# A change to a kernel

A Trainium2 kernel in raw Bass. Each change is traced through the code before it is run; then its result is given, and at the end why.

## The inputs

From the reference program:

~~~python
kernel_name = 'mk_xattn_ffn_d1_seqx_r2_36c7b2'
~~~

The reference program's inputs, by name, type and shape:

~~~text
x: float32 [32, 100, 512]
ctx_1024: float32 [32, 722, 512]
L0_xattn_WQ: float32 [512, 512]
L0_xattn_WK: float32 [512, 512]
L0_xattn_WV: float32 [512, 512]
L0_xattn_Wfc: float32 [512, 512]
L0_xattn_bfc: float32 [512]
L0_ffn_gate_w: float32 [16, 512]
L0_ffn_Wg: float32 [16, 1024, 512]
L0_ffn_Wu: float32 [16, 1024, 512]
L0_ffn_Wd: float32 [16, 512, 1024]
L0_ffn_Ws_g: float32 [1024, 512]
L0_ffn_Ws_u: float32 [1024, 512]
L0_ffn_Ws_d: float32 [512, 1024]
~~~

## The kernel

This version passes the check below. Parts that the changes do not touch are left out, as marked.

~~~python
from contextlib import ExitStack
import numpy as np
import concourse.bass as bass
from concourse import mybir
P = 128
B, SQ, D = 32, 100, 512
NH = 16
DK = D // NH
KC = D // P
HC = P // DK
TOK = B * SQ
GB = 4
GT = GB * SQ
NG = B // GB
# ... lines 15 to 33 left out
ds = bass.ds
def ge(eng, sem, value):
    if not isinstance(value, int) or value > 0:
        eng.wait_ge(sem, value)
def ge_apart(eng, passed, sem, value):
    ge(eng, sem, value)
    if not isinstance(value, int):
        eng.sem_inc(passed, 1)
class Halves:
    def __init__(self, ctx, nc, name, shape):
        self.hi = ctx.enter_context(nc.sbuf_tensor(name + "_hi", shape, f32r))
        self.lo = ctx.enter_context(nc.sbuf_tensor(name + "_lo", shape, f32r))
def product(nc, out, lhs, rhs, li, ri, first, last):
    nc.tensor.matmul(out, lhs.hi[li], rhs.hi[ri], start=first, stop=False)
    nc.tensor.matmul(out, lhs.hi[li], rhs.lo[ri], start=False, stop=False)
    return nc.tensor.matmul(out, lhs.lo[li], rhs.hi[ri], start=False, stop=last)
def low_part(eng, lo, whole, hi):
    return eng.tensor_tensor(lo, whole, hi.bitcast(f32), ALU.subtract)
def attention(nc, t, logits):
    ctx = ExitStack()
    with ctx:
        def sb(name, shape, dt=f32):
            return ctx.enter_context(nc.sbuf_tensor(name, shape, dt))
        def sem(name):
            return ctx.enter_context(nc.semaphore(name))
        w = {m: Halves(ctx, nc, "w" + m, [P, KC, D]) for m in "kqvo"}
        xin = sb("xin", [SQ, GB, D])
        xn = sb("xn", [SQ, D])
        xT = Halves(ctx, nc, "xT", [P, KC, GT])
        craw = sb("craw", [P, KC, GT])
        cT = Halves(ctx, nc, "cT", [P, KC, GT])
        qT = Halves(ctx, nc, "qT", [P, KC, GT])
        kT = Halves(ctx, nc, "kT", [P, KC, GT])
        kbd = Halves(ctx, nc, "kbd", [P, KC, HC * SQ])
        v = [Halves(ctx, nc, f"v{i}", [SQ, D]) for i in range(2)]
        probs = sb("probs", [P, 2, NH * SQ])
        pT = Halves(ctx, nc, "pT", [SQ, KC, HC * SQ])
        yT = Halves(ctx, nc, "yT", [P, KC, SQ])
        xres = sb("xres", [SQ, D])
        x2 = sb("x2", [SQ, 2, D])
        xn2 = sb("xn2", [SQ, D])
        x2T = Halves(ctx, nc, "x2T", [P, KC, GT])
        gate = Halves(ctx, nc, "gate", [P, KC, E])
        gate_raw = sb("gate_raw", [P, KC, E])
        lgT = sb("lgT", [E, GT])
        ident = sb("ident", [P, P])
        own = sb("own", [P, HC])
# ... lines 81 to 85 left out
        mv2 = sb("mv2", [SQ, 2, 2])
# ... lines 87 to 89 left out
        A = ctx.enter_context(nc.psum_tensor("psA", [P, KC, 512], f32))
# ... lines 91 to 102 left out
        x_in = [sem(f"x_in{i}") for i in range(GB)]
# ... lines 104 to 114 left out
        PV_full, y_hi, y_lo = sem("PV_full"), sem("y_hi"), sem("y_lo")
        O_full, biased, x2_done = sem("O_full"), sem("biased"), sem("x2_done")
        ln2_stats, ln2_mv, ln2_eps, ln2_rstd, xn2_done = (sem(s) for s in
            ("ln2_stats", "ln2_mv", "ln2_eps", "ln2_rstd", "xn2_done"))
        x2t_full, x2T_hi, x2T_lo = sem("x2t_full"), sem("x2T_hi_s"), sem("x2T_lo_s")
        LG_full, lgT_done, LGt_full, lg_done = (sem(s) for s in
            ("LG_full", "lgT_done", "LGt_full", "lg_done"))
        x2_out = [sem(f"x2_out{i}") for i in range(2)]
        xn2_out = sem("xn2_out")
        x2T_out = sem("x2T_out")
        def stage(j):
            third = probs[:, :, :].rearrange("p i n -> p (i n)")[:, ds(j % WB * 2 * D, 2 * D)]
            return third.rearrange("p (k n) -> p k n", k=2)
        def part(m, j):
            return m[:, 2 * (j % 2):2 * (j % 2) + 2, :]
        def has(n):
            return not isinstance(n, int) or 0 <= n < B
        def has_next(g, b):
            return b == GB - 1 and not (isinstance(g, int) and g >= NG - 1)
        def uses_before(g, b):
            return 2 * KC * (min(g + 1, NG) if isinstance(g, int) else g + 1) + KC * (GB * g + b - 1)
        def uses_p(g, b, c):
            return uses_before(g, b) + (c + 2 if c >= 2 and has_next(g, b) else c) + 1
        def uses_kq(g, i):
            return uses_before(g, GB - 1) + (2, 3, 6, 7, 8, 9, 10, 11)[i] + 1
        def uses_kq_of(g, i):
            return i + 1 if isinstance(g, int) and g == 0 else uses_kq(g - 1, i)
        HH = NH // 2
        def groups(eng, step):
            for b in range(GB):
                step(0, b)
            with eng.Fori(1, NG - 2) as g:
                for b in range(GB):
                    step(g, b)
            for g in (NG - 2, NG - 1):
                for b in range(GB):
                    step(g, b)
            for b in range(3):
                step(NG, b)
        dve_passed, pool_passed, pe_passed = sem("dve_passed"), sem("pool_passed"), sem("pe_passed")
        block = ctx.enter_context(nc.Block())
        @block.sync
        def _(sp):
            def load_x(m, slot):
                sp.dma_start(xin[:, slot, :], t.x[ds(m * SQ, SQ), :]).then_inc(x_in[slot], 16)
            def load_w(j):
                src = t.w["kqvo"[j // 2]].rearrange("(k p) n -> p k n", p=P)
                sp.dma_start(stage(j), part(src, j)).then_inc(w_in[j % WB], 16)
            def load_ctx(g):
                sp.dma_start(craw[:, :, :], t.ctxT.rearrange("(k p) n -> p k n", p=P)
                             [:, :, ds(g * GT, GT)]).then_inc(ctx_in, 16)
            load_x(0, 0)
            load_ctx(0)
            load_w(0)
            load_w(1)
            for m in range(1, GB):
                load_x(m, m)
            for j in range(2, WS):
                ge(sp, w_lo, j - WB + 1)
                load_w(j)
                if j == WB:
                    sp.wait_ge(xn_done, 1)
                    load_x(4, 0)
            sp.dma_start(mask[:, :], t.mask).then_inc(consts_in, 16)
            sp.dma_start(bias[:, :], t.bfc.partition_broadcast(SQ)).then_inc(consts_in, 16)
            sp.dma_start(gate_raw[:, :, :], t.gateT.rearrange("(k p) n -> p k n", p=P)).then_inc(gate_in, 16)
            sp.wait_ge(ctx_lo, GB)
            load_ctx(1)
            for m in range(5, 8):
                sp.wait_ge(xn_done, m - 3)
                load_x(m, m % GB)
            def step(g, b):
                n = g * GB + b
                if b == 3 and not (isinstance(g, int) and g >= NG - 2):
                    sp.wait_ge(ctx_lo, n + 5)
                    load_ctx(g + 2)
                if has(n + 8) and not (isinstance(g, int) and g >= NG - 2):
                    ge(sp, xn_done, n + 5)
                    load_x(n + 8, b)
# ... lines 194 to 201 stand in the diff
                if b == 2 and has(n - 6):
                    sp.wait_ge(x2T_lo, n - 2)
                    for side, dst in ((x2T.hi, t.x2T_hi), (x2T.lo, t.x2T_lo)):
                        sp.dma_start(dst[:, :, ds((g - 1) * GT, GT)], side[:, :, :].bitcast(f32)).then_inc(x2T_out, 16)
            groups(sp, step)
            for i in range(2):
                sp.wait_ge(x2_out[i], 16 * B // 2)
            sp.wait_ge(xn2_out, 16 * B)
            sp.wait_ge(x2T_out, 32 * NG)
        @block.gpsimd
        def _(pool):
            pool.memset(ident[:, :], 0.0).then_inc(setup, 1)
            pool.memset(half[:, :], -0.5).then_inc(setup, 1)
            pool.wait_ge(setup, 2)
            pool.affine_select(out=ident[:, :], in_=ident[:, :], compare_op=ALU.not_equal, fill=1.0,
                               base=0, pattern=[[-1, P]], channel_multiplier=1).then_inc(setup, 1)
            def rstd(mv, slot, stat, eps_done, done, count):
                ge_apart(pool, pool_passed, stat, count)
                var = mv[:, slot, 1:2]
                pool.tensor_scalar(var, var, EPS, None, ALU.add).then_inc(eps_done, 1)
                pool.wait_ge(eps_done, count)
                pool.tensor_tensor(var, var, half[:, :], ALU.pow).then_inc(done, 1)
            def ctx_split(m, b):
                pool.wait_ge(ctx_hi, m + 1)
                s = slice(b * SQ, (b + 1) * SQ)
                low_part(nc.gpsimd, cT.lo[:, :, s], craw[:, :, s], cT.hi[:, :, s]).then_inc(ctx_lo, 1)
            def kbd_split(n, b):
                ge(pool, S_full, n)
                pool.tensor_tensor(kbd.lo[:, :, :].rearrange("p c (j k) -> p c j k", j=HC),
                                   kT.lo[:, :, b * SQ:(b + 1) * SQ].bitcast(f32).unsqueeze(2)
                                   .broadcast_to([P, KC, HC, SQ]),
                                   own[:, :].unsqueeze(1).unsqueeze(3).broadcast_to([P, KC, HC, SQ]),
                                   ALU.mult).then_inc(kbd_lo, 1)
            rstd(mv1, 0, ln1_mv, ln1_eps, ln1_rstd, 1)
            pool.memset(kbd.hi[:, :, :].bitcast(f32), 0.0).then_inc(setup, 1)
            pool.memset(own[:, :], 0.0).then_inc(setup, 1)
            pool.wait_ge(setup, 5)
            pool.affine_select(out=own[:, :], in_=own[:, :], compare_op=ALU.is_ge, fill=1.0, base=-DK,
                               pattern=[[-DK, HC]], channel_multiplier=1).then_inc(setup, 1)
            pool.wait_ge(setup, 6)
            pool.affine_select(out=own[:, :], in_=own[:, :], compare_op=ALU.is_ge, fill=0.0, base=0,
                               pattern=[[-DK, HC]], channel_multiplier=1).then_inc(setup, 1)
            for b in range(GB):
                if b < 2:
                    ctx_split(b, b)
                rstd(mv1, (b + 1) % 2, ln1_mv, ln1_eps, ln1_rstd, b + 2)
            pool.wait_ge(setup, 7)
            pool.wait_ge(B_dve, KC)
            kbd_split(0, 0)
            def normalise(n, b, half):
                heads = slice(half * HH, (half + 1) * HH)
                scores = probs[0:SQ, b % 2, :].rearrange("p (h k) -> p h k", h=NH)[:, heads, :]
                pool.wait_ge(inverted, 2 * n + half + 1)
                pool.tensor_tensor(scores, scores, total[:, b % 2, heads].unsqueeze(2).broadcast_to([SQ, HH, SQ]),
                                   ALU.mult).then_inc(normed, 1)
            def step(g, b):
                n = g * GB + b
# ... lines 259 to 266 left out
                if has(n) and b < GB - 1:
                    kbd_split(n + 1, b + 1)
                if has_next(g, b):
# ... lines 270 to 275 left out
                if has(n - 2):
                    rstd(mv2, b % 2, ln2_mv, ln2_eps, ln2_rstd, n - 1)
# ... lines 278 to 283 left out
        def _(act):
            def copy(out, in_):
                return nc.scalar.activation(out, in_, ACT.Copy)
            def w_split(j):
                act.wait_ge(w_in[j % WB], 16 * (j // WB + 1))
                copy(part(w["kqvo"[j // 2]].hi, j), stage(j)).then_inc(w_hi, 1)
            def xT_split(m, b):
                act.wait_ge(xt_full, m + 1)
                copy(xT.hi[:, :, b * SQ:(b + 1) * SQ], C[:, 0:KC * SQ].rearrange("p (k n) -> p k n", k=KC))\
                    .then_inc(xT_hi, 1)
            def ctx_split(m, b, g):
                if b == 0:
                    act.wait_ge(ctx_in, 16 * (g + 1))
                s = slice(b * SQ, (b + 1) * SQ)
                copy(cT.hi[:, :, s], craw[:, :, s]).then_inc(ctx_hi, 1)
            def kbd_split(n, b):
                for j in range(HC):
                    q = slice(DK * j, DK * (j + 1))
                    last = copy(kbd.hi[q, :, j * SQ:(j + 1) * SQ], kT.hi[q, :, b * SQ:(b + 1) * SQ].bitcast(f32))
                last.then_inc(kbd_hi, 1)
            for b in range(GB):
                ctx_split(b, b, 0)
            for b in range(GB):
                w_split(2 * b)
                w_split(2 * b + 1)
                xT_split(b, b)
            act.wait_ge(gate_in, 16)
            copy(gate.hi[:, :, :], gate_raw[:, :, :]).then_inc(gate_hi, 1)
            act.wait_ge(setup, 5)
            def kq_hi(i, use):
                act.wait_ge(B_full, use)
                copy((kT if i < KC else qT).hi[:, i % KC, :], Bk[i % 2][:, 0:GT]).then_inc(B_act, 1)
            def v_split(b, n):
                act.wait_ge(V_full, n + 1)
                ge(act, PV_full, n - 1)
                copy(v[b % 2].hi[:, :], Dk[0:SQ, :]).then_inc(v_hi, 1)
# ... lines 320 to 325 left out
            def exponentials(n, b, c):
                if c % 2 == 0:
                    act.wait_ge(shift_done, 2 * n + c // 2 + 1)
                for h in range(c * HC, (c + 1) * HC):
                    scores = probs[0:SQ, b % 2, h * SQ:(h + 1) * SQ]
                    last = nc.scalar.activation(scores, scores, ACT.Exp, bias=peak[:, b % 2, h:h + 1], scale=DK ** -0.5,
# ... lines 332 to 334 left out
            def p_hi(g, b, c):
                act.wait_ge(B_full, uses_p(g, b, c))
                copy(pT.hi[:, c, :], Bk[c % 2][0:SQ, 0:HC * SQ]).then_inc(B_act, 1)
            def x2T_split(g, b, n):
                act.wait_ge(x2t_full, n - 2)
                o = (b + 1) % GB
                if o == 0 and not (isinstance(g, int) and g == 0):
                    ge(act, x2T_out, 32 * g)
                copy(x2T.hi[:, :, o * SQ:(o + 1) * SQ],
                     C[:, 0:KC * SQ].rearrange("p (k n) -> p k n", k=KC)).then_inc(x2T_hi, 1)
            def logits_turned_in(g):
                act.wait_ge(LG_full, g)
                copy(lgT[:, :], C[0:E, 0:GT]).then_inc(lgT_done, 1)
            def logits_out(g):
                act.wait_ge(LGt_full, g)
                copy(logits[:, ds((g - 1) * GB * E, GB * E)], C[0:SQ, 0:GB * E]).then_inc(lg_done, 1)
            def step(g, b):
                n = g * GB + b
                if has(n + 4) and b == 3:
                    ctx_split(n + 4, b, g + 1)
                if has(n - 1):
                    ge(act, PV_full, n - 1)
                    for c in (0, 1):
                        p_hi(g, b, c)
                if has(n) and b < GB - 1:
                    act.wait_ge(S_full, n + 1)
                    kbd_split(n + 1, b + 1)
                if has(n - 7) and b == 3:
                    logits_turned_in(g)
                if not has_next(g, b) and has(n - 1):
                    for c in (2, 3):
                        p_hi(g, b, c)
                if has(n):
                    exponentials(n, b, 0)
                if has_next(g, b):
                    kq_hi(0, uses_kq(g, 0))
                if has(n - 7) and b == 3:
                    logits_out(g)
                if has_next(g, b):
                    kq_hi(1, uses_kq(g, 1))
                if has(n + 4) and b == 3:
                    xT_split(n + 4, b)
                if has_next(g, b):
                    for c in (2, 3):
                        p_hi(g, b, c)
                    exponentials(n, b, 1)
                    for i in (2, 3):
# ... lines 382 to 395 stand in the diff
                    for i in (4, 5):
                        kq_hi(i, uses_kq(g, i))
                if has(n - 3) and b == 3:
                    x2T_split(g, b, n)
                if has(n):
                    exponentials(n, b, 2)
                if has(n + 1):
                    v_split(b + 1, n + 1)
                if has_next(g, b):
                    for i in (6, 7):
                        kq_hi(i, uses_kq(g, i))
                if has(n - 3) and b < 3:
                    x2T_split(g, b, n)
                if has(n + 4) and b < 3:
                    ctx_split(n + 4, b, g + 1)
                if has(n):
                    exponentials(n, b, 3)
                if isinstance(g, int) and g == NG and b == 2:
                    logits_turned_in(g)
                    logits_out(g)
            groups(act, step)
        @block.vector
        def _(dve):
            def w_split(j):
                dve.wait_ge(w_hi, j + 1)
                low_part(nc.vector, part(w["kqvo"[j // 2]].lo, j), stage(j), part(w["kqvo"[j // 2]].hi, j)).then_inc(w_lo, 1)
            def ln1_first(m, slot, g_loads):
                ge(dve, ln1_mv, m)
                dve.wait_ge(x_in[slot], 16 * g_loads)
                nc.vector.bn_stats(stats1[:, 0, :], xin[:, slot, :]).then_inc(ln1_stats, 1)
                ge(dve, xn_done, m - 1)
                ge_apart(dve, dve_passed, ln1_stats, m + 1)
                nc.vector.bn_aggr(mv1[:, slot % 2, :], stats1[:, 0, :]).then_inc(ln1_mv, 1)
            def ln1_second(m, slot):
                dve.wait_ge(ln1_rstd, m + 1)
                ge(dve, xt_full, m)
                nc.vector.tensor_scalar(xn[:, :], xin[:, slot, :], mv1[:, slot % 2, 0:1],
                                        mv1[:, slot % 2, 1:2], ALU.subtract, ALU.mult).then_inc(xn_done, 1)
            def xT_split(m, b):
                dve.wait_ge(xT_hi, m + 1)
                s = slice(b * SQ, (b + 1) * SQ)
                low_part(nc.vector, xT.lo[:, :, s], C[:, 0:KC * SQ].rearrange("p (k n) -> p k n", k=KC),
                         xT.hi[:, :, s]).then_inc(xT_lo, 1)
            ln1_first(0, 0, 1)
            ln1_second(0, 0)
            for b in (2, 3):
                dve.wait_ge(ctx_hi, b + 1)
                s = slice(b * SQ, (b + 1) * SQ)
                low_part(nc.vector, cT.lo[:, :, s], craw[:, :, s], cT.hi[:, :, s]).then_inc(ctx_lo, 1)
            for b in range(GB):
                w_split(2 * b)
# ... lines 447 to 453 stand in the diff
            def kq_lo(i, use):
                side = kT if i < KC else qT
                dve.wait_ge(B_act, use)
                low_part(nc.vector, side.lo[:, i % KC, :], Bk[i % 2][:, 0:GT], side.hi[:, i % KC, :]).then_inc(B_dve, 1)
            def v_split(b, n):
                dve.wait_ge(v_hi, n + 1)
                low_part(nc.vector, v[b % 2].lo[:, :], Dk[0:SQ, :], v[b % 2].hi[:, :]).then_inc(v_lo, 1)
            for i in range(2 * KC):
                kq_lo(i, i + 1)
            v_split(0, 0)
            def halves(n, b, half):
                heads = slice(half * HH, (half + 1) * HH)
                scores = probs[0:SQ, b % 2, :].rearrange("p (h k) -> p h k", h=NH)[:, heads, :]
                return scores, peak[:, b % 2, heads]
            def masks(g, n, b, half):
                scores, _ = halves(n, b, half)
                chunks = slice(half * KC // 2, (half + 1) * KC // 2)
                if half == 0:
                    dve.wait_ge(S_full, n + 1)
                    if not (isinstance(g, int) and g == 0 and b < 2):
                        dve.wait_ge(B_full, uses_p(g, b - 1, 3) if b else uses_p(g - 1, 3, 3))
                nc.vector.tensor_tensor(
                    scores.rearrange("p (c j) k -> p c j k", j=HC),
                    A[0:SQ, chunks, 0:HC * SQ].rearrange("p c (j k) -> p c j k", j=HC),
                    mask[:, :].unsqueeze(1).unsqueeze(1).broadcast_to([SQ, KC // 2, HC, SQ]),
                    ALU.add).then_inc(masked, 1)
            def peaks(n, b, half):
                scores, top = halves(n, b, half)
                dve.wait_ge(masked, 2 * n + half + 1)
                nc.vector.tensor_reduce(top, scores, AX.X, ALU.max).then_inc(peaked, 1)
                dve.wait_ge(peaked, 2 * n + half + 1)
                nc.vector.tensor_scalar(top, top, -DK ** -0.5, None, ALU.mult).then_inc(shift_done, 1)
            def invert(n, b, half):
                heads = slice(half * HH, (half + 1) * HH)
                dve.wait_ge(exped, 2 * n + half + 1)
                nc.vector.reciprocal(total[:, b % 2, heads], total[:, b % 2, heads]).then_inc(inverted, 1)
            def p_lo(g, b, c):
                dve.wait_ge(B_act, uses_p(g, b, c))
                low_part(nc.vector, pT.lo[:, c, :], Bk[c % 2][0:SQ, 0:HC * SQ], pT.hi[:, c, :]).then_inc(B_dve, 1)
            def x2T_split(b, n):
                dve.wait_ge(x2T_hi, n - 2)
                o = (b + 1) % GB
                low_part(nc.vector, x2T.lo[:, :, o * SQ:(o + 1) * SQ],
                         C[:, 0:KC * SQ].rearrange("p (k n) -> p k n", k=KC),
                         x2T.hi[:, :, o * SQ:(o + 1) * SQ]).then_inc(x2T_lo, 1)
            def residual(g, b, n):
                dve.wait_ge(O_full, n - 1)
                dve.wait_ge(biased, n - 1)
                stored = g * 2 + b // 2 - 1
                ge(dve, x2_out[b % 2], 16 * stored)
                nc.vector.tensor_tensor(x2[:, b % 2, :], Dk[0:SQ, :], xres[:, :], ALU.add).then_inc(x2_done, 1)
            def p_los(g, b, cs):
                for c in cs:
                    p_lo(g, b, c)
# ... lines 508 to 513 stand in the diff
                if has(n + 5):
                    ln1_first(n + 5, (b + 1) % GB, g + 2 + (b + 1) // GB)
                if has(n):
# ... lines 517 to 548 stand in the diff
                    nc.vector.bn_aggr(mv2[:, b % 2, :], stats2[:, 0, :]).then_inc(ln2_mv, 1)
                if has(n) and not nxt:
                    invert(n, b, 0)
                if nxt:
                    kq_los(g, (4, 5))
                if has(n - 3) and b == 3:
# ... lines 555 to 574 stand in the diff
            def turn(src, dst_full):
                for k in range(KC):
                    last = nc.tensor.transpose(C[:, k * SQ:(k + 1) * SQ], src[:, k * P:(k + 1) * P], ident[0:SQ, 0:SQ])
                last.then_inc(dst_full, 1)
            pe.wait_ge(setup, 3)
            for b in range(GB):
                pe.wait_ge(xn_done, b + 1)
                ge(pe, xT_lo, b)
                turn(xn, xt_full)
            def kq(i, use):
                if not isinstance(use, int) or use > 2:
                    pe.wait_ge(B_dve, use - 2)
                weights, moving = (w["k"], cT) if i < KC else (w["q"], xT)
                for k in range(KC):
                    last = product(nc, Bk[i % 2][:, 0:GT], weights, moving,
                                   (slice(None), k, slice((i % KC) * P, (i % KC + 1) * P)),
                                   (slice(None), k, slice(None)), k == 0, k == KC - 1)
                last.then_inc(B_full, 1)
            def values(b):
                tokens = slice(b % GB * SQ, (b % GB + 1) * SQ)
                for k in range(KC):
                    last = product(nc, Dk[0:SQ, :], cT, w["v"], (slice(None), k, tokens),
                                   (slice(None), k, slice(None)), k == 0, k == KC - 1)
                last.then_inc(V_full, 1)
            pe.wait_ge(ctx_lo, GB)
            pe.wait_ge(w_lo, 2)
            for i in range(KC):
                kq(i, i + 1)
            pe.wait_ge(xT_lo, GB)
            pe.wait_ge(w_lo, 4)
            for i in range(KC, 2 * KC):
                kq(i, i + 1)
            pe.wait_ge(w_lo, 6)
            values(0)
            def p_turn(g, b, n, c):
                if c % 2 == 0:
                    pe.wait_ge(normed, 2 * (n - 1) + c // 2 + 1)
                pe.wait_ge(B_dve, uses_p(g, b, c) - 2)
                for j in range(HC):
                    h = c * HC + j
                    last = nc.tensor.transpose(Bk[c % 2][0:SQ, j * SQ:(j + 1) * SQ],
                                               probs[0:SQ, (b + 1) % 2, h * SQ:(h + 1) * SQ], ident[0:SQ, 0:SQ])
                last.then_inc(B_full, 1)
            def x2_turn(g, b, n):
                pe.wait_ge(xn2_done, n - 2)
                if has(n + 4):
                    pe.wait_ge(xT_lo, n + 5)
                else:
                    ge(pe, x2T_lo, n - 3)
                    ge(pe, lg_done, g if b == 3 else g - 1)
                turn(xn2, x2t_full)
            def router(g, n):
                pe.wait_ge(x2T_lo, GB * g)
                if not isinstance(g, int) or g == 1:
                    pe.wait_ge(gate_lo, 1)
                for k in range(KC):
                    last = product(nc, C[0:E, 0:GT], gate, x2T, (slice(None), k, slice(None)),
                                   (slice(None), k, slice(None)), k == 0, k == KC - 1)
                last.then_inc(LG_full, 1)
            def router_turn(g):
                ge_apart(pe, pe_passed, lgT_done, g)
                for i in range(GB):
# ... lines 637 to 639 left out
            def x_turn(g, b, n):
                pe.wait_ge(xn_done, n + 5)
                ge(pe, x2T_lo, n - 3)
                if b == 3:
                    ge(pe, lg_done, g)
                turn(xn, xt_full)
            def attend(g, b, n, chunks):
                if has(n):
                    pe.wait_ge(masked, 2 * n + 2)
                else:
                    pe.wait_ge(y_lo, n - 1)
                for c in chunks:
                    pe.wait_ge(B_dve, uses_p(g, b, c))
                    last = product(nc, A[:, c, 0:HC * SQ], v[(b + 1) % 2], pT,
                                   (slice(None), slice(c * P, (c + 1) * P)),
                                   (slice(None), c, slice(None)), True, True)
                if c == KC - 1:
                    last.then_inc(PV_full, 1)
            def project(g, b, n):
                if isinstance(g, int) and g == 0 and b == 2:
                    pe.wait_ge(w_lo, 8)
                pe.wait_ge(y_lo, n - 1)
                if has(n):
                    pe.wait_ge(v_lo, n + 1)
                else:
                    pe.wait_ge(x2_done, n - 2)
                for c in range(KC):
                    last = product(nc, Dk[0:SQ, :], yT, w["o"], (slice(None), c, slice(None)),
                                   (slice(None), c, slice(None)), c == 0, c == KC - 1)
                last.then_inc(O_full, 1)
            def step(g, b):
                n = g * GB + b
                first_group = isinstance(g, int) and g == 0
                if has(n):
                    pe.wait_ge(kbd_hi, n + 1)
                    pe.wait_ge(kbd_lo, n + 1)
                    if first_group and b == 1:
                        pe.wait_ge(masked, 2)
                    ge(pe, y_lo, n - 1)
                    for c in range(KC):
                        if b == 0:
                            pe.wait_ge(B_dve, uses_kq_of(g, KC + c))
                        last = product(nc, A[0:SQ, c, 0:HC * SQ], qT, kbd, (slice(None), c, slice(b * SQ, (b + 1) * SQ)),
                                       (slice(None), c, slice(None)), True, True)
                    last.then_inc(S_full, 1)
                if has(n - 1):
                    for c in (0, 1):
                        p_turn(g, b, n, c)
                if has(n - 2):
                    project(g, b, n)
                if has(n - 7) and b == 3:
                    router(g, n)
                if has_next(g, b):
                    pe.wait_ge(ctx_lo, n + 5)
                    kq(0, uses_kq(g, 0))
                if has(n - 7) and b == 3:
                    router_turn(g)
                if has_next(g, b):
                    kq(1, uses_kq(g, 1))
                    x_turn(g, b, n)
# ... lines 700 to 707 stand in the diff
                    for i in (2, 3):
# ... lines 709 to 714 stand in the diff
                        kq(i, uses_kq(g, i))
                if has(n - 3) and b == 3:
                    x2_turn(g, b, n)
                if has(n + 1):
                    ge(pe, x2_done, n - 1)
                    if first_group and b < 2:
                        pe.wait_ge(v_lo, n + 1)
                    values(b + 1)
                if has_next(g, b):
                    for i in (6, 7):
                        kq(i, uses_kq(g, i))
                if has(n - 3) and b < 3:
                    x2_turn(g, b, n)
                if isinstance(g, int) and g == NG and b == 2:
                    router(g, n)
                    router_turn(g)
            groups(pe, step)
def feed_forward(nc, t, logits):
    ctx = ExitStack()
    with ctx:
        def sb(name, shape, dt=f32):
            return ctx.enter_context(nc.sbuf_tensor(name, shape, dt))
        def sem(name):
            return ctx.enter_context(nc.semaphore(name))
        RG, RD = 4, 4
        gu_raw = sb("gu_raw", [P, RG, 2 * KC * P])
        dn_raw = sb("dn_raw", [P, RD, D])
        gu = Halves(ctx, nc, "gu", [P, FC, 2 * KC * P])
        dn = Halves(ctx, nc, "dn", [P, FC, D])
        xT = [Halves(ctx, nc, "xT0", [P, KC, N0]), Halves(ctx, nc, "xT1", [P, KC, SLOTS])]
        h = Halves(ctx, nc, "h", [P, FC, N0])
        hg = sb("hg", [P, 2, N0])
        out_tile = sb("out_tile", [P, N0 // P, D])
        xg = sb("xg", [P, XT_N, D])
        ident = sb("ident2", [P, P])
        prob = sb("prob", [SQ, B, E])
        rstat = sb("rstat", [SQ, B])
        rowsT = sb("rowsT", [P, TT, SQ])
        rows2 = sb("rows2", [P, SQ])
        row_base = sb("row_base_sb", [P, TT])
        top_w = sb("top_w", [P, TT, CAP])
        top8 = sb("top8", [P, TT, 8])
        top_i = sb("top_i", [P, TT, 2, 8], u32)
        top_row = sb("top_row", [P, TT, CAP], u32)
        idx = sb("idx", [P, XT_N * E], u32)
# ... lines 760 to 810 left out
        def _(sp):
            def load_unit(s, f):
                k = FC * s + f
                ge(sp, gu_lo, k - RG + 1)
                sp.dma_start(gu_raw[:, f % RG, :], t.wgu[ds(s, 1), :, f, :].rearrange("s p n -> (s p) n"))\
                    .then_inc(gu_in[f % RG], 16)
                ge(sp, dn_lo, k - RD + 1)
                sp.dma_start(dn_raw[:, f % RD, :], t.wdn[ds(s, 1), :, f, :].rearrange("s p n -> (s p) n"))\
                    .then_inc(dn_in[f % RD], 16)
            def load_tokens(p, par):
                n, _ = spec(p)
                ge(sp, gu_full, FC * (p - 1))
                for dst, src in ((xT[par].hi, t.x2T_hi), (xT[par].lo, t.x2T_lo)):
                    sp.dma_start(dst[:, :, 0:n].bitcast(f32), src[:, :, ds(shared_row(p), n)]).then_inc(xt_in[par], 16)
# ... lines 825 to 838 left out
            passes(sp, shared, expert)
        @block.gpsimd
        def _(pool):
# ... lines 842 to 846 left out
            def shared(p, par):
                for i in range(spec(p)[1]):
                    ge_apart(pool, pool_passed, base_out[i], 16 * p)
                    pool.dma_start(out_tile[:, i, :], t.x2[ds(shared_row(p) + i * P, P), :]).then_inc(base_in[i], 16)
                if isinstance(p, int) and p == 1:
                    pool.wait_ge(picked, TT)
                    for src, dst in ((top_row, t.slot_row), (top_w, t.slot_w)):
                        for j in range(TT):
                            for i in range(XT_N):
                                b = j * (P // E) * CT
                                pool.dma_start(dst[i * E:(i + 1) * E, b:b + P // E * CT]
                                               .rearrange("e (b c) -> b e c", c=CT),
                                               src[:, j, i * CT:(i + 1) * CT]).then_inc(slots_out, 16)
                if isinstance(p, int) and p == 2:
                    pool.wait_ge(slots_out, 16 * 2 * TT * XT_N)
                    for dst, src in ((idx, t.slot_row), (wgt, t.slot_w)):
                        pool.dma_start(dst[:, :], src.rearrange("k p -> p k"), allow_slow_non_contiguous=True).then_inc(idx_in, 16)
# ... lines 864 to 866 left out
                for i in range(spec(p)[1]):
                    ge_apart(pool, pool_passed, summed, tiles_before(p) + i + 1)
                    pool.dma_start(t.out[ds(shared_row(p) + i * P, P), :], out_tile[:, i, :]).then_inc(base_out[i], 16)
# ... lines 870 to 872 left out
            def of_expert(table, e):
                return table[:, :].rearrange("p (i e) -> p i e", e=E)[:, :, ds(e, 1)]
            def gather(e):
# ... lines 876 to 879 left out
                for i in range(XT_N):
                    ge_apart(pool, pool_passed, xt_full, XT_N * (e - 1) + i + 1)
                    pool.indirect_dma_start(xg[:, i, :], None, t.xn2,
# ... lines 883 to 898 left out
        def unit_weights(f, which, k):
            o = (which * KC + k) * P
            return slice(None), f, slice(o, o + P)
        @block.tensor
        def _(pe):
            def ffn(p, par, s, after=None):
                n, tiles = spec(p)
                q0 = FC * p
                for f in range(FC + 1):
                    if f < FC:
                        pe.wait_ge(gu_lo, FC * s + f + 1)
                        ge(pe, gelu_done, q0 + f - 1)
                        ge(pe, hg_done, q0 + f - 1)
                        for which, bank in ((0, G[f % 2]), (1, U[f % 2])):
                            for k in range(KC):
                                last = product(nc, bank[:, 0:n], gu, xT[par], unit_weights(f, which, k),
                                               (slice(None), k, slice(0, n)), k == 0, k == KC - 1)
                        last.then_inc(gu_full, 1)
                    if f >= 1:
# ... lines 918 to 922 left out
                        for i in range(tiles):
                            last = product(nc, Y[i][:, :], h, dn, (slice(None), u, slice(i * P, (i + 1) * P)),
                                           (slice(None), u, slice(None)), u == 0, u == FC - 1)
# ... lines 926 to 940 left out
            def turn_next(e):
                def after(f):
# ... lines 943 to 946 left out
                    ge(pe, x_lo, XT_N * e + i)
# ... lines 948 to 978 left out
        def _(act):
            def copy(out, in_):
                return nc.scalar.activation(out, in_, ACT.Copy)
            def gu_split(s, f):
                act.wait_ge(gu_in[f % RG], 16 * (s * (FC // RG) + f // RG + 1))
                copy(gu.hi[:, f, :], gu_raw[:, f % RG, :]).then_inc(gu_hi, 1)
            def dn_split(s, f):
                act.wait_ge(dn_in[f % RD], 16 * (s * (FC // RD) + f // RD + 1))
                copy(dn.hi[:, f, :], dn_raw[:, f % RD, :]).then_inc(dn_hi, 1)
# ... lines 988 to 992 left out
            def ffn(p, par, s, split_next, turn):
                n, _ = spec(p)
                q0 = FC * p
                for f in range(FC):
                    act.wait_ge(gu_full, q0 + f + 1)
                    ge(act, h_lo, q0 + f - 1)
                    nc.scalar.activation(hg[:, f % 2, 0:n], G[f % 2][:, 0:n], ACT.Gelu).then_inc(gelu_done, 1)
                    act.wait_ge(hg_done, q0 + f + 1)
                    ge(act, dn_full, q0 + f - FC + 1)
                    copy(h.hi[:, f, 0:n], hg[:, f % 2, 0:n]).then_inc(h_hi, 1)
# ... lines 1003 to 1013 left out
            def turned(e, par, i):
                act.wait_ge(xt_full, XT_N * e + i + 1)
                copy(xT[par].hi[:, :, i * P:(i + 1) * P], X[:, :].rearrange("p (k n) -> p k n", k=KC)).then_inc(x_hi, 1)
# ... lines 1017 to 1022 left out
            def expert(e, par):
# ... lines 1024 to 1026 left out
                ge(act, scattered, 16 * XT_N * e)
# ... lines 1028 to 1030 left out
                for i in range(XT_N):
                    nc.scalar.activation(out_tile[:, i, :], Y[i][:, :], ACT.Copy, scale=wgt[:, ds(i * E + e, 1)]).then_inc(eo_done, 1)
# ... lines 1033 to 1036 left out
        def _(dve):
            def gu_split(s, f):
                dve.wait_ge(gu_hi, FC * s + f + 1)
                low_part(nc.vector, gu.lo[:, f, :], gu_raw[:, f % RG, :], gu.hi[:, f, :]).then_inc(gu_lo, 1)
            def dn_split(s, f):
                dve.wait_ge(dn_hi, FC * s + f + 1)
                low_part(nc.vector, dn.lo[:, f, :], dn_raw[:, f % RD, :], dn.hi[:, f, :]).then_inc(dn_lo, 1)
# ... lines 1044 to 1047 left out
            nc.vector.tensor_tensor(prob[:, :, :], lg, wide, ALU.subtract).then_inc(route, 1)
# ... lines 1049 to 1053 left out
            nc.vector.tensor_tensor(prob[:, :, :], prob[:, :, :], wide, ALU.mult).then_inc(route, 1)
# ... lines 1055 to 1076 left out
            def turned(e, par, i):
                dve.wait_ge(x_hi, XT_N * e + i + 1)
                s = slice(i * P, (i + 1) * P)
                low_part(nc.vector, xT[par].lo[:, :, s], X[:, :].rearrange("p (k n) -> p k n", k=KC),
                         xT[par].hi[:, :, s]).then_inc(x_lo, 1)
            def ffn(p, par, s, split_next, turn):
                n, _ = spec(p)
                q0 = FC * p
                for f in range(FC):
                    dve.wait_ge(gelu_done, q0 + f + 1)
                    nc.vector.tensor_tensor(hg[:, f % 2, 0:n], U[f % 2][:, 0:n], hg[:, f % 2, 0:n], ALU.mult)\
                        .then_inc(hg_done, 1)
                    dve.wait_ge(h_hi, q0 + f + 1)
                    low_part(nc.vector, h.lo[:, f, 0:n], hg[:, f % 2, 0:n], h.hi[:, f, 0:n]).then_inc(h_lo, 1)
# ... lines 1091 to 1125 left out
def kernel(x, ctx_1024, L0_xattn_WQ, L0_xattn_WK, L0_xattn_WV, L0_xattn_Wfc, L0_xattn_bfc, L0_ffn_gate_w,
# ... lines 1127 to 1157 left out
    t.x2 = nc.dram_tensor("after_attention", (TOK, D), f32, kind="Internal").ap()
    t.xn2 = nc.dram_tensor("after_attention_normed", (TOK, D), f32, kind="Internal").ap()
    t.x2T_hi = nc.dram_tensor("normed_turned_hi", (P, KC, TOK), f32, kind="Internal").ap()
    t.x2T_lo = nc.dram_tensor("normed_turned_lo", (P, KC, TOK), f32, kind="Internal").ap()
# ... lines 1162 to 1166 left out
~~~

## The check

Each version is built for the chip and then run in the instruction-level simulator with its race detector on. The run must end, and the outputs must be finite and agree with the reference within bounds. A version can fail by a data race, a semaphore race, a deadlock, NaN or inf, wrong values, a read of memory that it has not written, or a refusal by the build. The simulator fills memory that was never written with NaN and refuses most reads of bytes that still belong to an earlier tile.

## Change 1, to the kernel above

~~~diff
--- before.py
+++ after.py
@@ -194,8 +194,9 @@
                 if has(n - 2):
                     sp.wait_ge(x2_done, n - 1)
                     sp.dma_start(t.x2[ds((n - 2) * SQ, SQ), :], x2[:, b % 2, :]).then_inc(x2_out[b % 2], 16)
-                    sp.wait_ge(xn2_done, n - 1)
-                    sp.dma_start(t.xn2[ds((n - 2) * SQ, SQ), :], xn2[:, :]).then_inc(xn2_out, 16)
+                if has(n - 3):
+                    sp.wait_ge(xn2_done, n - 2)
+                    sp.dma_start(t.xn2[ds((n - 3) * SQ, SQ), :], xn2[:, :]).then_inc(xn2_out, 16)
                 if has(n - 1):
                     ge(sp, x2_done, n - 1)
                     sp.dma_start(xres[:, :], t.x[ds((n - 1) * SQ, SQ), :]).then_inc(xres_in, 16)
@@ -382,14 +383,14 @@
                         kq_hi(i, uses_kq(g, i))
                     act.wait_ge(B_act, uses_kq(g, KC - 1))
                     kbd_split(n + 1, 0)
-                if has(n + 4) and b < 3:
-                    xT_split(n + 4, b)
                 if has(n - 1):
                     act.wait_ge(PV_full, n)
                     ge(act, O_full, n - 1)
                     for j in range(HC):
                         q = slice(DK * j, DK * (j + 1))
                         copy(yT.hi[q, :, :], A[q, :, j * SQ:(j + 1) * SQ]).then_inc(y_hi, 1)
+                if has(n + 4) and b < 3:
+                    xT_split(n + 4, b)
                 if not has_next(g, b) and has(n):
                     exponentials(n, b, 1)
                 if has_next(g, b):
@@ -447,7 +448,8 @@
                 ln1_first(b + 1, (b + 1) % GB, 1 + (b + 1) // GB)
                 w_split(2 * b + 1)
                 xT_split(b, b)
-                ln1_second(b + 1, (b + 1) % GB)
+                if b + 1 < GB:
+                    ln1_second(b + 1, b + 1)
             dve.wait_ge(gate_hi, 1)
             low_part(nc.vector, gate.lo[:, :, :], gate_raw[:, :, :], gate.hi[:, :, :]).then_inc(gate_lo, 1)
             dve.wait_ge(consts_in, 32)
@@ -508,6 +510,19 @@
             def kq_los(g, chunks):
                 for i in chunks:
                     kq_lo(i, uses_kq(g, i))
+            def scale_x2(n, b):
+                dve.wait_ge(ln2_rstd, n - 2)
+                ge(dve, x2t_full, n - 3)
+                ge(dve, xn2_out, 16 * (n - 3))
+                i = (b + 1) % 2
+                nc.vector.tensor_scalar(xn2[:, :], x2[:, i, :], mv2[:, i, 0:1],
+                                        mv2[:, i, 1:2], ALU.subtract, ALU.mult).then_inc(xn2_done, 1)
+            def attended(n):
+                for j in range(HC):
+                    dve.wait_ge(y_hi, HC * (n - 1) + j + 1)
+                    q = slice(DK * j, DK * (j + 1))
+                    last = low_part(nc.vector, yT.lo[q, :, :], A[q, :, j * SQ:(j + 1) * SQ], yT.hi[q, :, :])
+                last.then_inc(y_lo, 1)
             def step(g, b):
                 n = g * GB + b
                 nxt = has_next(g, b)
@@ -517,32 +532,39 @@
                     masks(g, n, b, 0)
                 if has(n - 1):
                     p_los(g, b, (0, 1))
+                    invert(n - 1, b + 1, 1)
+                if nxt:
+                    if has(n - 4):
+                        x2T_split(b - 1, n - 1)
+                    ln1_second(n + 4, b)
                 if has(n):
+                    peaks(n, b, 0)
                     masks(g, n, b, 1)
-                    peaks(n, b, 0)
                 if not nxt and has(n - 1):
                     p_los(g, b, (2, 3))
                 if has(n - 2):
                     residual(g, b, n)
+                if not nxt:
+                    if has(n - 4) and b > 0:
+                        x2T_split(b - 1, n - 1)
+                    if has(n + 4):
+                        ln1_second(n + 4, b)
                 if has(n):
                     peaks(n, b, 1)
                 if nxt:
                     kq_los(g, (0, 1))
                     xT_split(n + 4, b)
                     p_los(g, b, (2, 3))
-                if nxt:
                     kq_los(g, (2, 3))
-                if has(n + 4) and not nxt:
+                    invert(n, b, 0)
+                if has(n - 3):
+                    scale_x2(n, b)
+                if has(n - 1):
+                    attended(n)
+                if not nxt and has(n + 4):
                     xT_split(n + 4, b)
-                if nxt:
-                    invert(n, b, 0)
-                if has(n - 1):
-                    for j in range(HC):
-                        dve.wait_ge(y_hi, HC * (n - 1) + j + 1)
-                        q = slice(DK * j, DK * (j + 1))
-                        last = low_part(nc.vector, yT.lo[q, :, :], A[q, :, j * SQ:(j + 1) * SQ], yT.hi[q, :, :])
-                    last.then_inc(y_lo, 1)
                 if has(n - 2):
+                    ge(dve, ln2_mv, n - 2)
                     dve.wait_ge(x2_done, n - 1)
                     nc.vector.bn_stats(stats2[:, 0, :], x2[:, b % 2, :]).then_inc(ln2_stats, 1)
                     ge_apart(dve, dve_passed, ln2_stats, n - 1)
@@ -555,20 +577,10 @@
                     x2T_split(b, n)
                 if has(n + 1):
                     v_split(b + 1, n + 1)
-                if has(n + 5):
-                    ln1_second(n + 5, (b + 1) % GB)
                 if nxt:
                     kq_los(g, (6, 7))
-                if has(n - 2):
-                    dve.wait_ge(ln2_rstd, n - 1)
-                    ge(dve, x2t_full, n - 2)
-                    ge(dve, xn2_out, 16 * (n - 2))
-                    nc.vector.tensor_scalar(xn2[:, :], x2[:, b % 2, :], mv2[:, b % 2, 0:1],
-                                            mv2[:, b % 2, 1:2], ALU.subtract, ALU.mult).then_inc(xn2_done, 1)
-                if has(n - 3) and b < 3:
+                if isinstance(g, int) and g == NG and b == 2:
                     x2T_split(b, n)
-                if has(n):
-                    invert(n, b, 1)
             groups(dve, step)
         @block.tensor
         def _(pe):
@@ -700,8 +712,6 @@
                 if has(n - 1):
                     for c in (2, 3):
                         p_turn(g, b, n, c)
-                if has(n + 4) and not has_next(g, b):
-                    x_turn(g, b, n)
                 if has(n - 1):
                     attend(g, b, n, (0, 1))
                 if has_next(g, b):
@@ -709,6 +719,8 @@
                         kq(i, uses_kq(g, i))
                 if has(n - 1):
                     attend(g, b, n, (2, 3))
+                if has(n + 4) and not has_next(g, b):
+                    x_turn(g, b, n)
                 if has_next(g, b):
                     pe.wait_ge(xT_lo, n + 5)
                     for i in (4, 5):
~~~

### Trace

1. Hunks in order.
- SP: the `t.xn2` store moves from token n-2 to n-3 (xn2, xn2_out, xn2_done).
- ACT: `xT_split` moves behind the yT.hi copies (C, A).
- DVE prologue: `ln1_second` of token 4 goes.
- DVE helpers: `scale_x2` (xn2, x2, mv2) and `attended` (yT.lo) are new.
- DVE step: `invert(.,1)`, `x2T_split` and `ln1_second` move to the next step. `peaks(.,0)` goes before `masks(.,1)`. The xn2 write becomes one token late, and a wait on ln2_mv is added.
- DVE tail: the removed xn2 block takes along its waits on ln2_rstd, x2t_full and xn2_out. A final `x2T_split` stays for g == NG, b == 2.
- PE: `x_turn` for b < 3 moves behind `attend(2,3)` (C).

2. LN1 counts. The prologue now gives xn_done 4. SP's loads of tokens 5, 6, 7 wait for 2, 3, 4, so all are met. Step 0 runs `ln1_second(4,0)`, giving 5; step n gives n+5, and step 27 gives 32. `load_x(n+8, b)` waits for n+5, which is exactly the last reader of slot b. `ln1_first(n+5)` waits xn_done n+4, so mv1 slot (n+5)%2, last used by token n+3, is free. The prologue's `rstd` reaches count 5, enough for token 4 in step 0.

3. xn reuse. `ln1_second(n+4)` waits xt_full n+4, produced by PE's `x_turn` of step n-1. PE's own wait is xn_done n+5. DVE reaches step n's `masks` only after PE has issued step n's scores, so the later `x_turn` placement makes no cycle.

4. x2T_split coverage. Step n handles token n-4 through `x2T_split(b - 1, n - 1)`: it waits x2T_hi n-3 and o = b. Steps 4, 5, 6 put tokens 1, 2, 3 at positions 1, 2, 3 on ACT; DVE follows in steps 5, 6, 7. Token 4 is in-step at step 7 (b = 3, o = 0), and b = 0 steps skip because b = 3 was already done. At the end, step 33 does token 29, step 34 does token 30 and then token 31 in the final line. The total is 32, with no repeat. In a `nxt` step at g = 0, `has(-1)` is false, correctly.

5. Does a late x2T_lo block anyone? PE `router` at n = 4g+3 waits 4g = n-3; DVE supplies it before `masks(.,1)`, needing only ACT's x2T_hi of step n-1. SP at b = 2 waits n-2, supplied in DVE step b = 3 (at g == NG, by the final line of DVE step b = 2). Up to that point DVE needs, among others, x_in (loaded three steps before), S_full, B_full, B_act and exped, none from SP's later work. The xres load precedes that SP wait in its step. No cycle closes here.

6. Bank C. `x_turn` waits x2T_lo n-3, so token n-4 has been read. For n = 1 this wait vanishes; the last user is token 4 of xT, read by DVE `xT_split` in step 0. xn_done 6 comes from step 1, behind that read on DVE, whose queue the Trainium skill's PSUM page calls strict FIFO. At n = 3 `x2_turn` waits xT_lo 8. Step 0's turn is behind PE's `xT_lo >= GB`. ACT and DVE reads of C are chained by x2T_hi and xT_hi, so the bank collision that page describes does not arise.

7. xn2. In step n DVE waits x2t_full n-3 and xn2_out 16(n-3), so tokens up to n-4 are turned and stored. PE `x2_turn` waits xn2_done n-2, SP the same. SP's last store is at n = 34, token 31, giving 16·32 for the final wait. One store is in flight at a time.

8. x2 and mv2 have two slots while xn2 is now written a step later. Can `residual` at step n overwrite x2[b%2] under `scale_x2` of step n-1, token n-4? `residual` waits O_full n-1; PE's `project` follows its `x2_turn` of step n-1, which waited xn2_done n-3. That count is the scale of token n-4, so the overwrite is ordered. The same chain protects mv2[b%2] before `bn_aggr`. `scale_x2` uses (b+1)%2, the parity of n-3; Pool's ln2_rstd n-2 comes from step n-1.

9. Softmax. `peaks(n,b,0)` waits masked 2n+1, met by `masks(.,0)` alone. ACT may then exponentiate heads 0-7 while `masks(.,1)` writes heads 8-15: disjoint. PE `attend` waits masked 2n+2, which needs neither its own output nor ACT's later work. `invert(n - 1, b + 1, 1)` raises inverted to 2n, before `invert(n,.,0)` makes 2n+1; step 32 covers token 31. `p_turn` c = 0, 1 needs only normed 2n-1, so DVE's `p_los(0,1)` before the invert is satisfiable. c = 2 follows it. Pool's lines placing `normalise` are left out; the printed waits show no cycle.

10. ACT and DVE order for b < 3. PE: attend, `x_turn`; ACT: yT.hi, xT.hi, `exponentials(.,1)`; DVE: `scale_x2`, `attended`, `xT_split`, later `invert(.,0)`. Each wait points to earlier work of the others. For b = 3, `x_turn` precedes `p_turn(2)`, ACT's `xT_split` precedes `p_hi(2)`, and DVE has `ln1_second` ahead of `peaks(.,0)`, `xT_split` and `p_los(2,3)`: consistent. The earlier `invert(n,b,0)` there needs exponentials 0 and 1, which ACT issues before kq_hi(2).

11. stats2: `ge(dve, ln2_mv, n - 2)` makes the previous `bn_aggr` complete before `bn_stats` rewrites it. At n = 2 it is zero and skipped. yT: `attended` keeps its y_hi waits and single y_lo increment. The added operations are old ones with legal operands; no buffer grows.

12. Forecast: no fault found. The riskiest new access is `residual` reusing x2[b%2] one step after `scale_x2` reads it, closed by `dve.wait_ge(O_full, n - 1)` together with PE's `xn2_done` wait in `x2_turn`. Remaining doubt lies in the unprinted Pool order.

Verdict before the run: it passes the check (chance of passing: 86 in 100).

### Result

The version deadlocked.

~~~text
DeadlockException: Deadlock detected!
simulate(): machine quiescent with 61 timeline(s) still parked — deadlock:
  core 0 I-1621: parked on SemWait { wait: SyncWait { sync_type: semaphore, id: 155, ant_name: Some("LG_full"), wait_mode: sem_ge_imm, wait_value: Some(7), wait_reg: None }, receive_overhead_ns: 8 }
  core 0 I-2837: parked on SemWait { wait: SyncWait { sync_type: semaphore, id: 127, ant_name: Some("B_act"), wait_mode: sem_ge_imm, wait_value: Some(187), wait_reg: None }, receive_overhead_ns: 7 }
[cut]
~~~

## Trying a fix

The cut message leaves waits for LG_full 7 and B_act 187. LG_full 7 is ACT's `logits_turned_in(7)` at g = 7, b = 3, n = 31. There `uses_before` is 64 + 120 = 184, so B_act 187 is DVE's `p_lo` of chunk 2. ACT issues `p_hi` of chunk 2 only after `logits_turned_in`, and LG_full 7 needs PE's `router(7)`, which waits x2T_lo 28. The change puts token 27's `x2T_split(b - 1, n - 1)` behind `p_los(g, b, (2, 3))` when `nxt` is false, so the 28th increment stands behind DVE's own wait. Trace step 5 took the early position of the `nxt` branch for every step. With ACT and PE orders kept, the repair must supply x2T_lo 28 before those chunks. Moving the DVE split does that and keeps the deferral; ACT and PE orders stay.

~~~diff
--- before.py
+++ after.py
@@ -541,13 +541,12 @@
                     peaks(n, b, 0)
                     masks(g, n, b, 1)
+                if not nxt and has(n - 4) and b > 0:
+                    x2T_split(b - 1, n - 1)
                 if not nxt and has(n - 1):
                     p_los(g, b, (2, 3))
                 if has(n - 2):
                     residual(g, b, n)
-                if not nxt:
-                    if has(n - 4) and b > 0:
-                        x2T_split(b - 1, n - 1)
-                    if has(n + 4):
-                        ln1_second(n + 4, b)
+                if not nxt and has(n + 4):
+                    ln1_second(n + 4, b)
                 if has(n):
                     peaks(n, b, 1)
~~~

The moved split waits only x2T_hi n-3, which ACT raises in step n-1, so it can run before chunks 2 and 3. At n = 31 x2T_lo reaches 28, `router(7)` runs, and ACT goes on to `p_hi`. Counts and operands stay the same, and bank C is still released by the same increment. The remaining risk is a fault in the drain steps 32 to 34 or a race that the deadlock hid; the printed waits there appear satisfiable. Chance of passing: 87 in 100.

The patched version passed the check.

The run confirms that moving the split ahead of `p_los(g, b, (2, 3))` cures the deadlock, and that steps 32 to 34 hide no second fault that the check finds; the patched version was not run on a chip. It orders more than the fault needs: at b = 1 and b = 2 of every group, where `has_next` is false as well, those chunks now also stand behind the split's `x2T_hi` wait once `has(n - 4)` is true. Limiting the early place to b = 3 would keep the change's order there.

## Why change 1 failed

Each engine's in-order stream stops at its first unmet wait, as the code's program order shows, so an increment must not stand behind a wait that depends on it. g = 7, b = 3 is the only b = 3 step where `has_next` is false. The earlier passing kernel split token 27 at the end of step 30, under `if has(n - 3) and b < 3:`, before DVE reached the waits of step 31.

A chip would hang too (not run): the Trainium skill's page on debugging hangs names an unsatisfiable set of semaphore waits as a cause.

The trace in hindsight. Step 5 ran no last b = 3 trip with numbers, although `has_next(7, 3)` is false by its printed definition. Its "DVE supplies it before `masks(.,1)`" speaks of the b = 3 steps that run `router`, not of every step as the text on the fix puts it, and it holds there only under `if nxt:`.

Step 10 left the same gap. Its b = 3 check follows `x_turn`, `xT_split` and `kq_hi`, the order of a step with a next group. ACT's `logits_turned_in(g)` ahead of the non-next `p_hi` was never set against DVE's order. Step 9's "the printed waits show no cycle" fails too if it is read beyond the softmax waits.

Step 12 then put the remaining doubt in Pool's order, whereas the cycle runs through ACT, PE and DVE in printed lines. The counts in steps 2, 4, 7 and 8 stand on recount, and the patched version keeps them.

To carry over. When work is delayed to the next loop step and placed differently in two branches, run each branch with the steps that take it, the last group's included, and list, per engine, what stands before the delayed increment and what waits for it.
